# A change to a kernel

A Trainium2 kernel in Tile. Each change is traced through the code before it is run; then its result is given, and at the end why.

## The inputs

The reference program's inputs, by name, type and shape:

~~~text
x: float32 [1250, 768]
src: int32 [20000]
dst: int32 [20000]
L0_gnn_norm_g: float32 [768]
L0_gnn_norm_b: float32 [768]
L0_gnn_W1: float32 [768, 768]
L0_gnn_a_src1: float32 [4, 192]
L0_gnn_a_dst1: float32 [4, 192]
L0_gnn_b1: float32 [768]
L0_gnn_W2: float32 [768, 192]
L0_gnn_a_src2: float32 [2, 96]
L0_gnn_a_dst2: float32 [2, 96]
L0_gnn_b2: float32 [192]
L0_gnn_Wu: float32 [960, 768]
L0_gnn_bu: float32 [768]
L0_mix_w_qkv: float32 [768, 2304]
L0_mix_w_proj: float32 [768, 768]
L0_mix_b_proj: float32 [768]
L0_ffn_router_w: float32 [768, 8]
L0_ffn_w_gate: float32 [8, 768, 768]
L0_ffn_w_up: float32 [8, 768, 768]
L0_ffn_w_down: float32 [8, 768, 768]
L0_ffn_ws_gate: float32 [768, 384]
L0_ffn_ws_up: float32 [768, 384]
L0_ffn_ws_down: float32 [384, 768]
L0_ffn_sg_w: float32 [768, 1]
L0_ffn_sg_b: float32 [1]
~~~

## The kernel

This version passes the check below.

~~~python
from contextlib import ExitStack
import concourse.bass as bass
import concourse.tile as tile
from concourse import mybir
from concourse.masks import make_identity
from concourse._compat import with_exitstack
F32 = mybir.dt.float32
F16 = mybir.dt.float16
BF16 = mybir.dt.bfloat16
I16 = mybir.dt.int16
I32 = mybir.dt.int32
AF = mybir.ActivationFunctionType
ALU = mybir.AluOpType
AX = mybir.AxisListType
PSUM = bass.MemoryType.PSUM
P = 128
TP = 125
NT = 10
N = TP * NT
D = 768
KD = D // P
HALF = D // 2
CHUNKS = [(0, 375), (375, 375), (750, 500)]
EPS = 1e-5
SLOPE = 0.2
H1, C1 = 4, 192
H2, C2 = 2, 96
NH, HD = 12, 64
NPAIR = NH // 2
NE, HID, HS = 8, 768, 384
ECH = 160
BIG = 1.0e30
def part_bcast(ap, parts, n):
    return bass.AP(tensor=ap.tensor, offset=ap.offset, ap=[[0, parts], [1, n]])
@with_exitstack
def gps_block(ctx: ExitStack, tc: tile.TileContext, x, src, dst, norm_g, norm_b, W1, a_src1, a_dst1, b1,
              W2, a_src2, a_dst2, b2, Wu, bu, w_qkv, w_proj, b_proj, router_w, w_gate, w_up, w_down,
              ws_gate, ws_up, ws_down, sg_w, sg_b, out):
    nc = tc.nc
    const = ctx.enter_context(tc.tile_pool(name="const", bufs=1))
    big = ctx.enter_context(tc.tile_pool(name="big", bufs=1))
    acc = big.tile([TP, NT, D], F32, name="acc")
    x_t = x.rearrange("(t p) d -> p t d", p=TP)
    for t in range(NT):
        nc.sync.dma_start(acc[:, t, :], x_t[:, t, :])
    src_i = const.tile([TP, ECH], I32, name="src_i")
    dst_i = const.tile([TP, ECH], I32, name="dst_i")
    nc.scalar.dma_start(src_i, src.rearrange("(p c) -> p c", p=TP))
    nc.scalar.dma_start(dst_i, dst.rearrange("(p c) -> p c", p=TP))
    gcol = const.tile([P, KD], F32, name="gcol")
    bcol = const.tile([P, KD], F32, name="bcol")
    b1col = const.tile([C2, 2 * H1], F32, name="b1col")
    b2col = const.tile([C2, H2], F32, name="b2col")
    sgb = const.tile([TP, 1], F32, name="sgb")
    nc.scalar.dma_start(gcol, norm_g.rearrange("(k p) -> p k", p=P))
    nc.scalar.dma_start(bcol, norm_b.rearrange("(k p) -> p k", p=P))
    nc.scalar.dma_start(b1col, b1.rearrange("(k p) -> p k", p=C2))
    nc.scalar.dma_start(b2col, b2.rearrange("(k p) -> p k", p=C2))
    nc.scalar.dma_start(sgb, part_bcast(sg_b, TP, 1))
    ident = const.tile([P, P], F32, name="ident")
    make_identity(nc, ident)
    sel = const.tile([8, 8, P], F32, name="sel")
    nc.vector.tensor_copy(sel, ident[:8, :8, None].to_broadcast([8, 8, P]))
    pair_mask = const.tile([P, P], F32, name="pair_mask")
    nc.vector.memset(pair_mask, 0.0)
    nc.vector.memset(pair_mask[0:HD, 0:HD], 1.0)
    nc.vector.memset(pair_mask[HD:P, HD:P], 1.0)
    node = const.tile([TP, N], F16, name="node")
    nc.gpsimd.iota(node, pattern=[[1, N]], base=0, channel_multiplier=0, allow_small_or_imprecise_dtypes=True)
    rev = const.tile([TP, NT, NE], F32, name="rev")
    nc.gpsimd.iota(rev, pattern=[[0, NT], [-1, NE]], base=NE, channel_multiplier=0,
                   allow_small_or_imprecise_dtypes=True)
    src_f = const.tile([TP, ECH], F32, name="src_f")
    dst_f = const.tile([TP, ECH], F32, name="dst_f")
    nc.vector.tensor_copy(src_f, src_i)
    nc.vector.tensor_copy(dst_f, dst_i)
    def weights(dst_tile, w):
        nc.sync.dma_start(dst_tile, w.rearrange("(k p) f -> p k f", p=P))
    def normalize(pool, dst_tile, src_tile, name):
        st = pool.tile([TP, 2, 6], F32, name=f"{name}_st", tag="ln_st")
        for s in range(2):
            nc.vector.bn_stats(st[:, s, :], src_tile[:, s * HALF:(s + 1) * HALF])
        mv = pool.tile([TP, 2], F32, name=f"{name}_mv", tag="ln_mv")
        nc.vector.bn_aggr(mv, st)
        s = pool.tile([TP, 4], F32, name=f"{name}_s", tag="ln_s")
        ve, r, q, y = (s[:, i:i + 1] for i in range(4))
        nc.vector.tensor_scalar(ve, mv[:, 1:2], EPS, None, op0=ALU.add)
        nc.scalar.activation(r, ve, AF.Sqrt)
        nc.vector.reciprocal(y, r)
        nc.vector.tensor_mul(q, y, y)
        nc.vector.tensor_mul(q, q, ve)
        nc.vector.tensor_scalar(q, q, -0.5, 1.5, op0=ALU.mult, op1=ALU.add)
        nc.vector.tensor_mul(r, q, y)
        nc.vector.tensor_scalar(dst_tile, src_tile, mv[:, 0:1], r, op0=ALU.subtract, op1=ALU.mult)
    wpool = ctx.enter_context(tc.tile_pool(name="wpool", bufs=1))
    h1pool = ExitStack()
    h1p = h1pool.enter_context(tc.tile_pool(name="h1p", bufs=1))
    h1 = h1p.tile([TP, NT, H1, C1 + 1], F32, name="h1")
    s1 = h1p.tile([TP, NT, 2 * H1], F32, name="s1")
    nc.gpsimd.memset(h1[:, :, :, C1:C1 + 1], 1.0)
    xnpool = ExitStack()
    xnp = xnpool.enter_context(tc.tile_pool(name="xnp", bufs=1))
    xnT = xnp.tile([P, KD, N], F32, name="xnT")
    with tc.tile_pool(name="ph1", bufs=1) as p1, tc.tile_pool(name="ph1w", bufs=2) as p1w, \
            tc.tile_pool(name="ph1ps", bufs=2, space=PSUM) as ps:
        w1 = wpool.tile([P, KD, D], F32, name="w1", tag="w")
        weights(w1, W1)
        wu = p1.tile([P, KD, D], F32, name="wu")
        weights(wu, Wu[0:D, :])
        a1 = p1.tile([TP, 2, D], F32, name="a1")
        nc.scalar.dma_start(a1[:, 0, :], part_bcast(a_src1, TP, D))
        nc.scalar.dma_start(a1[:, 1, :], part_bcast(a_dst1, TP, D))
        bias = p1.tile([TP, 2, D], F32, name="bias")
        nc.scalar.dma_start(bias[:, 0, :], part_bcast(bu, TP, D))
        nc.scalar.dma_start(bias[:, 1, :], part_bcast(b_proj, TP, D))
        nc.gpsimd.tensor_add(bias[:, 0, :], bias[:, 0, :], bias[:, 1, :])
        xgT = p1.tile([P, KD, N], F32, name="xgT")
        for t in range(NT):
            tok = slice(t * TP, (t + 1) * TP)
            xn = p1w.tile([TP, D], F32, name="xn")
            normalize(p1w, xn, acc[:, t, :], f"ln1_{t}")
            nc.gpsimd.tensor_add(acc[:, t, :], acc[:, t, :], bias[:, 0, :])
            for k0 in range(0, KD, 3):
                pt = ps.tile([P, 3, TP], F32, name="pt", tag="tr")
                for k in range(3):
                    nc.tensor.transpose(pt[:, k, :], xn[:, (k0 + k) * P:(k0 + k + 1) * P], ident[:TP, :TP])
                nc.scalar.copy(xnT[:, k0:k0 + 3, tok], pt)
            xg = p1w.tile([TP, D], F32, name="xg")
            normalize(p1w, xg, xn, f"ln2_{t}")
            for k0 in range(0, KD, 3):
                pt = ps.tile([P, 3, TP], F32, name="ptg", tag="tr")
                for k in range(3):
                    nc.tensor.transpose(pt[:, k, :], xg[:, (k0 + k) * P:(k0 + k + 1) * P], ident[:TP, :TP])
                for k in range(3):
                    nc.scalar.activation(xgT[:, k0 + k, tok], pt[:, k, :], AF.Identity,
                                         bias=bcol[:, k0 + k:k0 + k + 1], scale=gcol[:, k0 + k:k0 + k + 1])
            ph = ps.tile([TP, 2, 512], F32, name="ph", tag="mm", bufs=3)
            for s in range(2):
                for k in range(KD):
                    nc.tensor.matmul(ph[:, s, :HALF], xgT[:, k, tok], w1[:, k, s * HALF:(s + 1) * HALF],
                                     start=(k == 0), stop=(k == KD - 1))
                nc.scalar.copy(h1[:, t, 2 * s:2 * s + 2, :C1],
                               ph[:, s, :HALF].rearrange("p (h c) -> p h c", h=2))
            for j in range(2):
                pr = p1w.tile([TP, H1, C1], F32, name="pr")
                nc.gpsimd.tensor_mul(pr, h1[:, t, :, :C1], a1[:, j, :].rearrange("p (h c) -> p h c", h=H1))
                nc.vector.tensor_reduce(s1[:, t, j * H1:(j + 1) * H1], pr, axis=AX.X, op=ALU.add)
            pu = ps.tile([TP, 2, 512], F32, name="pu", tag="mm", bufs=3)
            for s in range(2):
                for k in range(KD):
                    nc.tensor.matmul(pu[:, s, :HALF], xnT[:, k, tok], wu[:, k, s * HALF:(s + 1) * HALF],
                                     start=(k == 0), stop=(k == KD - 1))
            nc.vector.tensor_add(acc[:, t, :].rearrange("p (s d) -> p s d", s=2), pu[:, :, :HALF],
                                 acc[:, t, :].rearrange("p (s d) -> p s d", s=2))
    with tc.tile_pool(name="ph2", bufs=1) as p2, tc.tile_pool(name="ph2w", bufs=2) as p2w:
        wp = wpool.tile([P, KD, D], F32, name="wp", tag="w")
        weights(wp, w_proj)
        atT = p2.tile([P, NPAIR, N], F32, name="atT")
        def elu1(pool, dst_tile, ps_in, shape, tag):
            e = pool.tile(shape, F32, name=f"e_{tag}", tag=f"e_{tag}")
            nc.vector.tensor_scalar(e, ps_in, 0.0, None, op0=ALU.min)
            nc.scalar.activation(e, e, AF.Exp)
            nc.vector.scalar_tensor_tensor(dst_tile, ps_in, 0.0, e, op0=ALU.max, op1=ALU.add)
        with tc.tile_pool(name="ph2ps", bufs=2, space=PSUM) as ps:
            for pr in range(NPAIR):
                wq = p2w.tile([P, KD, 3, P], F32, name="wq")
                for j in range(3):
                    nc.sync.dma_start(wq[:, :, j, :], w_qkv[:, j * D + pr * P:j * D + (pr + 1) * P].rearrange(
                        "(k p) f -> p k f", p=P))
                pkv = ps.tile([P, P + 1], F32, name="pkv")
                for t in range(NT):
                    tok = slice(t * TP, (t + 1) * TP)
                    pp = ps.tile([TP, 2, P], F32, name="pp")
                    for k in range(KD):
                        nc.tensor.matmul(pp, xnT[:, k, tok], wq[:, k, 1:3, :], start=(k == 0), stop=(k == KD - 1))
                    ks = p2w.tile([TP, P], F32, name="ks", bufs=3)
                    elu1(p2w, ks, pp[:, 0, :], [TP, P], "k")
                    vs = p2w.tile([TP, P + 1], F32, name="vs", bufs=3)
                    nc.scalar.copy(vs[:, :P], pp[:, 1, :])
                    nc.gpsimd.memset(vs[:, P:P + 1], 1.0)
                    nc.tensor.matmul(pkv, ks, vs, start=(t == 0), stop=(t == NT - 1))
                kvs = p2w.tile([P, P + 1], F32, name="kvs")
                nc.scalar.copy(kvs, pkv)
                kvb = p2w.tile([P, 2, P], F32, name="kvb")
                nc.vector.tensor_mul(kvb[:, 0, :], kvs[:, :P], pair_mask)
                nc.vector.tensor_scalar(kvb[:, 1, :], pair_mask, kvs[:, P:P + 1], None, op0=ALU.mult)
                for c0, cw in CHUNKS:
                    pq = ps.tile([P, 512], F32, name="pq")
                    for k in range(KD):
                        nc.tensor.matmul(pq[:, :cw], wq[:, k, 0, :], xnT[:, k, c0:c0 + cw],
                                         start=(k == 0), stop=(k == KD - 1))
                    qs = p2w.tile([P, 512], F32, name="qs")
                    elu1(p2w, qs[:, :cw], pq[:, :cw], [P, cw], "q")
                    pn = ps.tile([P, 2, 512], F32, name="pn", bufs=1)
                    for j in range(2):
                        nc.tensor.matmul(pn[:, j, :cw], kvb[:, j, :], qs[:, :cw], start=True, stop=True)
                    z = p2w.tile([P, 512], F32, name="z")
                    nc.vector.reciprocal(z[:, :cw], pn[:, 1, :cw])
                    nc.vector.tensor_mul(atT[:, pr, c0:c0 + cw], pn[:, 0, :cw], z[:, :cw])
        with tc.tile_pool(name="ph2ps2", bufs=3, space=PSUM) as ps:
            for t in range(NT):
                tok = slice(t * TP, (t + 1) * TP)
                pu = ps.tile([TP, 2, 512], F32, name="pu2")
                for s in range(2):
                    for k in range(KD):
                        nc.tensor.matmul(pu[:, s, :HALF], atT[:, k, tok], wp[:, k, s * HALF:(s + 1) * HALF],
                                         start=(k == 0), stop=(k == KD - 1))
                nc.vector.tensor_add(acc[:, t, :].rearrange("p (s d) -> p s d", s=2), pu[:, :, :HALF],
                                     acc[:, t, :].rearrange("p (s d) -> p s d", s=2))
    xnpool.close()
    wsgu = wpool.tile([P, KD, 2, HS], F32, name="wsgu", tag="w")
    nc.sync.dma_start(wsgu[:, :, 0, :], ws_gate.rearrange("(k p) f -> p k f", p=P))
    nc.sync.dma_start(wsgu[:, :, 1, :], ws_up.rearrange("(k p) f -> p k f", p=P))
    with tc.tile_pool(name="graph", bufs=1) as gp:
        cntT = gp.tile([TP, NT, N], I16, name="cntT")
        absent = gp.tile([TP, NT, N], BF16, name="absent")
        with tc.tile_pool(name="oh", bufs=6) as ohp, tc.tile_pool(name="cnt", bufs=2) as cp, \
                tc.tile_pool(name="cntps", bufs=2, space=PSUM) as ps:
            for d0 in range(0, NT, 2):
                pc = [ps.tile([TP, 3, 512], F32, name=f"pc{i}", bufs=1) for i in range(2)]
                for c in range(ECH):
                    os_ = ohp.tile([TP, N], F16, name="os_")
                    nc.vector.tensor_scalar(os_, node, src_f[:, c:c + 1], None, op0=ALU.is_equal)
                    od = ohp.tile([TP, 2 * TP], F16, name="od")
                    nc.vector.tensor_scalar(od, node[:, d0 * TP:(d0 + 2) * TP], dst_f[:, c:c + 1], None,
                                            op0=ALU.is_equal)
                    for i in range(2):
                        for j, (c0, cw) in enumerate(CHUNKS):
                            nc.tensor.matmul(pc[i][:, j, :cw], od[:, i * TP:(i + 1) * TP], os_[:, c0:c0 + cw],
                                             start=(c == 0), stop=(c == ECH - 1))
                for i in range(2):
                    dt = d0 + i
                    cnt = cp.tile([TP, N], F32, name="cnt")
                    for j, (c0, cw) in enumerate(CHUNKS):
                        nc.scalar.copy(cnt[:, c0:c0 + cw], pc[i][:, j, :cw])
                    own = cnt[:, dt * TP:(dt + 1) * TP]
                    nc.gpsimd.tensor_add(own, own, ident[:TP, :TP])
                    nc.vector.tensor_scalar(absent[:, dt, :], cnt, 0.0, -BIG, op0=ALU.is_equal, op1=ALU.mult)
                    for st in range(0, NT, 4):
                        n = min(4, NT - st)
                        pt = ps.tile([TP, 4, TP], F32, name="ptc")
                        for k in range(n):
                            nc.tensor.transpose(pt[:, k, :], cnt[:, (st + k) * TP:(st + k + 1) * TP],
                                                ident[:TP, :TP])
                        nc.scalar.copy(cntT[:, st:st + n, dt * TP:(dt + 1) * TP], pt[:, :n, :])
        with tc.tile_pool(name="gat", bufs=1) as p3, tc.tile_pool(name="gatw", bufs=2) as pw, \
                tc.tile_pool(name="gatps", bufs=5, space=PSUM) as ps_a, \
                tc.tile_pool(name="gatps2", bufs=3, space=PSUM) as ps_m:
            w2 = p3.tile([C2, 2 * H1, H2 * C2], F32, name="w2")
            nc.sync.dma_start(w2, W2.rearrange("(k p) f -> p k f", p=C2))
            wub = p3.tile([C2, H2, D], F32, name="wub")
            nc.sync.dma_start(wub, Wu[D:D + H2 * C2, :].rearrange("(k p) f -> p k f", p=C2))
            a2 = p3.tile([TP, 2, H2 * C2], F32, name="a2")
            nc.scalar.dma_start(a2[:, 0, :], part_bcast(a_src2, TP, H2 * C2))
            nc.scalar.dma_start(a2[:, 1, :], part_bcast(a_dst2, TP, H2 * C2))
            h2 = p3.tile([TP, NT, H2, C2 + 1], F32, name="h2")
            s2 = p3.tile([TP, NT, 2 * H2], F32, name="s2")
            nc.gpsimd.memset(h2[:, :, :, C2:C2 + 1], 1.0)
            def rows(cols, n, name):
                r = p3.tile([8, N], F32, name=name, tag="rows")
                for j, (c0, cw) in enumerate(CHUNKS):
                    pt = ps_m.tile([P, 512], F32, name="m_row", tag="m")
                    for i in range(cw // TP):
                        nc.tensor.transpose(pt[:n, i * TP:(i + 1) * TP], cols[:, c0 // TP + i, :], ident[:TP, :TP])
                    nc.scalar.copy(r[:n, c0:c0 + cw], pt[:n, :cw])
                return r
            def spread(dst_tile, r, n, row, c0, cw):
                for o in range(0, cw, 500):
                    w = min(500, cw - o)
                    pt = ps_m.tile([P, 512], F32, name="m_spread", tag="m")
                    nc.tensor.matmul(pt[:TP, :w], sel[:n, row, :TP], r[:n, c0 + o:c0 + o + w], start=True, stop=True)
                    nc.scalar.copy(dst_tile[:, o:o + w], pt[:TP, :w])
            def gat(name, feats, sc, H, C, finish):
                srow = rows(sc[:, :, 0:H], H, f"{name}_srow")
                mx = p3.tile([TP, NT, H], F32, name=f"{name}_mx")
                for h in range(H):
                    ssb = pw.tile([TP, N], F32, name="ssb", bufs=1)
                    spread(ssb, srow, H, h, 0, N)
                    for dt in range(NT):
                        junk = pw.tile([TP, N], BF16, name="junk", bufs=1)
                        nc.vector.tensor_tensor_reduce(out=junk, in0=ssb, in1=absent[:, dt, :], scale=1.0,
                                                       scalar=-3.0e38, op0=ALU.add, op1=ALU.max,
                                                       accum_out=mx[:, dt, h:h + 1])
                sd = sc[:, :, H:2 * H]
                z = p3.tile([TP, NT, H], F32, name=f"{name}_z")
                nc.vector.tensor_add(z, mx, sd)
                em = p3.tile([TP, NT, H], F32, name=f"{name}_em")
                nc.vector.tensor_scalar(em, z, SLOPE, None, op0=ALU.mult)
                nc.vector.tensor_max(em, em, z)
                rc = p3.tile([TP, NT, 2 * H], F32, name=f"{name}_rc")
                nc.vector.tensor_sub(rc[:, :, 0:H], sd, em)
                nc.vector.tensor_scalar(z, sd, SLOPE, None, op0=ALU.mult)
                nc.vector.tensor_sub(rc[:, :, H:2 * H], z, em)
                ss02 = p3.tile([TP, NT, H], F32, name=f"{name}_ss02")
                nc.vector.tensor_scalar(ss02, sc[:, :, 0:H], SLOPE, None, op0=ALU.mult)
                rrow = rows(rc, 2 * H, f"{name}_rrow")
                W = N // 2
                for half in range(2):
                    for h in range(H):
                        r1 = pw.tile([TP, W], F32, name="r1")
                        spread(r1, rrow, 2 * H, h, half * W, W)
                        r2 = pw.tile([TP, W], F32, name="r2")
                        spread(r2, rrow, 2 * H, H + h, half * W, W)
                        pa = [ps_a.tile([TP, 512], F32, name="pa") for _ in range(NT // 2)]
                        for st in range(NT):
                            u = pw.tile([TP, W], F32, name="u", bufs=3)
                            nc.scalar.activation(u, r1, AF.Identity, bias=sc[:, st, h:h + 1])
                            v = pw.tile([TP, W], F32, name="v")
                            nc.gpsimd.tensor_scalar(v, r2, ss02[:, st, h:h + 1], 0.0, op0=ALU.add, op1=ALU.min)
                            nc.vector.scalar_tensor_tensor(u, u, 0.0, v, op0=ALU.min, op1=ALU.max)
                            nc.scalar.activation(u, u, AF.Exp)
                            nc.vector.tensor_mul(u, u, cntT[:, st, half * W:(half + 1) * W])
                            for i in range(NT // 2):
                                nc.tensor.matmul(pa[i][:, :C + 1], u[:, i * TP:(i + 1) * TP], feats[:, st, h, :],
                                                 start=(st == 0), stop=(st == NT - 1))
                        for i in range(NT // 2):
                            rd = pw.tile([TP, 1], F32, name="rd")
                            nc.vector.reciprocal(rd, pa[i][:, C:C + 1])
                            o = pw.tile([TP, C], F32, name="o")
                            nc.vector.tensor_scalar(o, pa[i][:, :C], rd, None, op0=ALU.mult)
                            finish(half * (NT // 2) + i, h, o)
            def finish1(t, h, o):
                pt = ps_m.tile([P, 512], F32, name="m_o", tag="m")
                for i in range(2):
                    nc.tensor.transpose(pt[:C2, i * TP:(i + 1) * TP], o[:, i * C2:(i + 1) * C2], ident[:TP, :TP])
                oT = pw.tile([C2, 2, TP], F32, name="oT")
                for i in range(2):
                    nc.scalar.activation(oT[:, i, :], pt[:C2, i * TP:(i + 1) * TP], AF.Identity,
                                         bias=b1col[:, 2 * h + i:2 * h + i + 1])
                pm = ps_m.tile([P, 512], F32, name="m_h2", tag="m")
                for i in range(2):
                    nc.tensor.matmul(pm[:TP, :H2 * C2], oT[:, i, :], w2[:, 2 * h + i, :], start=(i == 0), stop=(i == 1))
                pv = pm[:TP, :H2 * C2].rearrange("p (h c) -> p h c", h=H2)
                hv = h2[:, t, :, :C2]
                if h == 0:
                    nc.vector.tensor_copy(hv, pv)
                else:
                    nc.vector.tensor_add(hv, pv, hv)
            gat("g1", h1, s1, H1, C1, finish1)
            for t in range(NT):
                for j in range(2):
                    pr2 = pw.tile([TP, H2, C2], F32, name="pr2")
                    nc.gpsimd.tensor_mul(pr2, h2[:, t, :, :C2], a2[:, j, :].rearrange("p (h c) -> p h c", h=H2))
                    nc.vector.tensor_reduce(s2[:, t, j * H2:(j + 1) * H2], pr2, axis=AX.X, op=ALU.add)
            def finish2(t, h, o):
                pt = ps_m.tile([P, 512], F32, name="m_o2", tag="m")
                nc.tensor.transpose(pt[:C2, :TP], o, ident[:TP, :TP])
                oT = pw.tile([C2, TP], F32, name="oT2")
                nc.scalar.activation(oT, pt[:C2, :TP], AF.Identity, bias=b2col[:, h:h + 1])
                for s in range(2):
                    pm = ps_m.tile([P, 512], F32, name="m_u", tag="m")
                    nc.tensor.matmul(pm[:TP, :HALF], oT, wub[:, h, s * HALF:(s + 1) * HALF], start=True, stop=True)
                    av = acc[:, t, s * HALF:(s + 1) * HALF]
                    nc.vector.tensor_add(av, pm[:TP, :HALF], av)
            gat("g2", h2, s2, H2, C2, finish2)
    h1pool.close()
    fp = ctx.enter_context(tc.tile_pool(name="ffn", bufs=1))
    xfT = fp.tile([P, KD, N], F32, name="xfT")
    wsd = fp.tile([P, HS // P, D], F32, name="wsd")
    nc.sync.dma_start(wsd, ws_down.rearrange("(k p) f -> p k f", p=P))
    rw = fp.tile([P, KD, NE + 1], F32, name="rw")
    nc.scalar.dma_start(rw[:, :, 0:NE], router_w.rearrange("(k p) e -> p k e", p=P))
    nc.scalar.dma_start(rw[:, :, NE:NE + 1], sg_w.rearrange("(k p) e -> p k e", p=P))
    lg = fp.tile([TP, NT, NE + 1], F32, name="lg")
    gate = fp.tile([TP, NT, NE + 1], F32, name="gate")
    with tc.tile_pool(name="fln", bufs=2) as pw, tc.tile_pool(name="flnps", bufs=3, space=PSUM) as ps:
        for t in range(NT):
            tok = slice(t * TP, (t + 1) * TP)
            xf = pw.tile([TP, D], F32, name="xf")
            normalize(pw, xf, acc[:, t, :], f"ln3_{t}")
            for k0 in range(0, KD, 3):
                pt = ps.tile([P, 3, TP], F32, name="ptf")
                for k in range(3):
                    nc.tensor.transpose(pt[:, k, :], xf[:, (k0 + k) * P:(k0 + k + 1) * P], ident[:TP, :TP])
                nc.scalar.copy(xfT[:, k0:k0 + 3, tok], pt)
            pl = ps.tile([TP, NE + 1], F32, name="pl")
            for k in range(KD):
                nc.tensor.matmul(pl, xfT[:, k, tok], rw[:, k, :], start=(k == 0), stop=(k == KD - 1))
            nc.vector.tensor_copy(lg[:, t, :], pl)
        S3 = [TP, NT, NE]
        mx = pw.tile([TP, NT], F32, name="r_mx", bufs=1)
        nc.vector.tensor_reduce(mx, lg[:, :, 0:NE], axis=AX.X, op=ALU.max)
        pb = pw.tile(S3, F32, name="r_p", bufs=1)
        nc.vector.tensor_sub(pb, lg[:, :, 0:NE], mx[:, :, None].to_broadcast(S3))
        nc.scalar.activation(pb, pb, AF.Exp)
        nc.vector.tensor_reduce(mx, pb, axis=AX.X, op=ALU.add)
        nc.vector.reciprocal(mx, mx)
        nc.vector.tensor_mul(pb, pb, mx[:, :, None].to_broadcast(S3))
        top, hot = [], []
        for r in range(2):
            m = pw.tile([TP, NT], F32, name=f"r_m{r}", bufs=1)
            nc.vector.tensor_reduce(m, pb, axis=AX.X, op=ALU.max)
            o = pw.tile(S3, F32, name=f"r_o{r}", bufs=1)
            nc.vector.tensor_tensor(o, pb, m[:, :, None].to_broadcast(S3), ALU.is_equal)
            nc.vector.tensor_mul(o, o, rev)
            f = pw.tile([TP, NT], F32, name=f"r_f{r}", bufs=1)
            nc.vector.tensor_reduce(f, o, axis=AX.X, op=ALU.max)
            nc.vector.tensor_tensor(o, rev, f[:, :, None].to_broadcast(S3), ALU.is_equal)
            if r == 0:
                nc.vector.scalar_tensor_tensor(pb, o, -2.0, pb, op0=ALU.mult, op1=ALU.add)
            top.append(m)
            hot.append(o)
        den = pw.tile([TP, NT], F32, name="r_den", bufs=1)
        nc.vector.tensor_add(den, top[0], top[1])
        nc.vector.reciprocal(den, den)
        for r in range(2):
            nc.vector.tensor_mul(top[r], top[r], den)
            nc.vector.tensor_mul(hot[r], hot[r], top[r][:, :, None].to_broadcast(S3))
        nc.vector.tensor_add(hot[0], hot[0], hot[1])
        al = pw.tile([TP, NT], F32, name="r_al", bufs=1)
        nc.scalar.activation(al, lg[:, :, NE], AF.Sigmoid, bias=sgb)
        nc.vector.tensor_copy(gate[:, :, NE], al)
        nc.vector.tensor_scalar(al, al, -1.0, 1.0, op0=ALU.mult, op1=ALU.add)
        nc.vector.tensor_mul(gate[:, :, 0:NE], hot[0], al[:, :, None].to_broadcast(S3))
    out_t = out.rearrange("(t p) d -> p t d", p=TP)
    with tc.tile_pool(name="fw", bufs=1) as fw, tc.tile_pool(name="fs", bufs=3) as fs, \
            tc.tile_pool(name="fps", bufs=2, space=PSUM) as ps:
        def expert(e, wg, wu_, wd, nh, last):
            hT = fw.tile([P, nh, N], F32, name=f"hT_{e}", tag="hT")
            for c0, cw in CHUNKS:
                for f in range(nh):
                    pg = ps.tile([P, 512], F32, name="pg")
                    pu = ps.tile([P, 512], F32, name="pu3")
                    for pt, w in ((pg, wg), (pu, wu_)):
                        for k in range(KD):
                            nc.tensor.matmul(pt[:, :cw], w[:, k, f * P:(f + 1) * P], xfT[:, k, c0:c0 + cw],
                                             start=(k == 0), stop=(k == KD - 1))
                    sg = fs.tile([P, 512], F32, name="sg")
                    nc.scalar.activation(sg[:, :cw], pg[:, :cw], AF.Sigmoid)
                    nc.vector.tensor_mul(sg[:, :cw], sg[:, :cw], pg[:, :cw])
                    nc.vector.tensor_mul(hT[:, f, c0:c0 + cw], sg[:, :cw], pu[:, :cw])
            for t in range(NT):
                pd = ps.tile([TP, 2, 512], F32, name="pd")
                for s in range(2):
                    for f in range(nh):
                        nc.tensor.matmul(pd[:, s, :HALF], hT[:, f, t * TP:(t + 1) * TP],
                                         wd[:, f, s * HALF:(s + 1) * HALF], start=(f == 0), stop=(f == nh - 1))
                av = acc[:, t, :].rearrange("p (s d) -> p s d", s=2)
                nc.vector.scalar_tensor_tensor(av, pd[:, :, :HALF], gate[:, t, e:e + 1], av,
                                               op0=ALU.mult, op1=ALU.add)
                if last:
                    nc.sync.dma_start(out_t[:, t, :], acc[:, t, :])
        expert(NE, wsgu[:, :, 0, :], wsgu[:, :, 1, :], wsd, HS // P, False)
        for e in range(NE):
            wg = fw.tile([P, KD, HID], F32, name="wg")
            weights(wg, w_gate[e])
            wv = fw.tile([P, KD, HID], F32, name="wv")
            weights(wv, w_up[e])
            wd = fw.tile([P, KD, D], F32, name="wd")
            weights(wd, w_down[e])
            expert(e, wg, wv, wd, KD, e == NE - 1)
_G, _M, _F = "L0_gnn_", "L0_mix_", "L0_ffn_"
_INS = ["x", "src", "dst"] + [_G + n for n in (
    "norm_g", "norm_b", "W1", "a_src1", "a_dst1", "b1", "W2", "a_src2", "a_dst2", "b2", "Wu", "bu")] + [
    _M + n for n in ("w_qkv", "w_proj", "b_proj")] + [_F + n for n in (
        "router_w", "w_gate", "w_up", "w_down", "ws_gate", "ws_up", "ws_down", "sg_w", "sg_b")]
def kernel(**inputs):
    import numpy as _np
    import concourse.bacc as _bacc
    import concourse.tile as _tile
    from concourse.bass_utils import run_bass_kernel_spmd as _run
    nc = _bacc.Bacc("TRN2", target_bir_lowering=False, num_devices=1)
    arrays, args = {}, []
    for name in _INS:
        a = _np.ascontiguousarray(inputs[name])
        arrays[f"in_{name}_dram"] = a
        args.append(nc.dram_tensor(f"in_{name}_dram", a.shape, mybir.dt.from_np(a.dtype), kind="ExternalInput").ap())
    args.append(nc.dram_tensor("out_0_dram", (N, D), F32, kind="ExternalOutput").ap())
    with _tile.TileContext(nc) as tc:
        gps_block(tc, *args)
    r = _run(nc, [arrays], core_ids=[0])
    return r.results[0]["out_0_dram"]
~~~

## The check

Each version is built for the chip and then run in the instruction-level simulator with its race detector on. The run must end, and the outputs must be finite and agree with the reference within bounds. A version can fail by a data race, a semaphore race, a deadlock, NaN or inf, wrong values, a read of memory that it has not written, or a refusal by the build. The simulator fills memory that was never written with NaN and refuses most reads of bytes that still belong to an earlier tile. Tile gives a tile its slot at its first write; tiles of one tag take their slots in the order in which the code first writes them, while other ready work may be reordered; a deadlock over slots is found when the kernel is built.

## Change 1, to the kernel above

~~~diff
--- before.py
+++ after.py
@@ -29,6 +29,9 @@
 NPAIR = NH // 2
 NE, HID, HS = 8, 768, 384
 ECH = 160
+NSURE = -(-2 * N // P)
+NBLK = (2 * N + NE * (P - 1)) // P
+NSLOT = NBLK * P
 BIG = 1.0e30
 def part_bcast(ap, parts, n):
     return bass.AP(tensor=ap.tensor, offset=ap.offset, ap=[[0, parts], [1, n]])
@@ -67,9 +70,6 @@
     nc.vector.memset(pair_mask[HD:P, HD:P], 1.0)
     node = const.tile([TP, N], F16, name="node")
     nc.gpsimd.iota(node, pattern=[[1, N]], base=0, channel_multiplier=0, allow_small_or_imprecise_dtypes=True)
-    rev = const.tile([TP, NT, NE], F32, name="rev")
-    nc.gpsimd.iota(rev, pattern=[[0, NT], [-1, NE]], base=NE, channel_multiplier=0,
-                   allow_small_or_imprecise_dtypes=True)
     src_f = const.tile([TP, ECH], F32, name="src_f")
     dst_f = const.tile([TP, ECH], F32, name="dst_f")
     nc.vector.tensor_copy(src_f, src_i)
@@ -355,18 +355,51 @@
             gat("g2", h2, s2, H2, C2, finish2)
     h1pool.close()
     fp = ctx.enter_context(tc.tile_pool(name="ffn", bufs=1))
-    xfT = fp.tile([P, KD, N], F32, name="xfT")
-    wsd = fp.tile([P, HS // P, D], F32, name="wsd")
+    dram = ctx.enter_context(tc.tile_pool(name="slots", bufs=1, space=bass.MemoryType.DRAM))
+    xs = dram.tile([NSLOT, D], F32, name="xs")
+    ys = dram.tile([NSLOT, D], F32, name="ys")
+    xs_b = xs.rearrange("(b p) d -> b p d", p=P)
+    ys_b = ys.rearrange("(b p) d -> b p d", p=P)
+    g2 = fp.tile([TP, NT, 2], F32, name="g2")
+    al = fp.tile([TP, NT], F32, name="al")
+    slot = fp.tile([TP, 2, NT], I32, name="slot")
+    blk = fp.tile([TP, NBLK + 1], I32, name="blk")
+    xpool = ctx.enter_context(tc.tile_pool(name="xpool", bufs=1))
+    wa = ctx.enter_context(tc.tile_pool(name="wa", bufs=1))
+    sh = ExitStack()
+    shp = sh.enter_context(tc.tile_pool(name="shared", bufs=1))
+    xfT = shp.tile([P, KD, N], F32, name="xfT")
+    wsd = shp.tile([P, HS // P, D], F32, name="wsd")
     nc.sync.dma_start(wsd, ws_down.rearrange("(k p) f -> p k f", p=P))
-    rw = fp.tile([P, KD, NE + 1], F32, name="rw")
-    nc.scalar.dma_start(rw[:, :, 0:NE], router_w.rearrange("(k p) e -> p k e", p=P))
-    nc.scalar.dma_start(rw[:, :, NE:NE + 1], sg_w.rearrange("(k p) e -> p k e", p=P))
-    lg = fp.tile([TP, NT, NE + 1], F32, name="lg")
-    gate = fp.tile([TP, NT, NE + 1], F32, name="gate")
-    with tc.tile_pool(name="fln", bufs=2) as pw, tc.tile_pool(name="flnps", bufs=3, space=PSUM) as ps:
+    with tc.tile_pool(name="fln", bufs=2) as pw, tc.tile_pool(name="flnps", bufs=2, space=PSUM) as ps:
+        rw = pw.tile([P, KD, NE + 1], F32, name="rw", bufs=1)
+        nc.scalar.dma_start(rw[:, :, 0:NE], router_w.rearrange("(k p) e -> p k e", p=P))
+        nc.scalar.dma_start(rw[:, :, NE:NE + 1], sg_w.rearrange("(k p) e -> p k e", p=P))
+        lg = pw.tile([TP, NT, NE + 1], F32, name="lg", bufs=1)
+        zero = pw.tile([P, D], F32, name="zero", bufs=1)
+        nc.gpsimd.memset(zero, 0.0)
+        for j in range(NBLK):
+            nc.sync.dma_start(xs_b[j], zero)
+        for j in range(NSURE, NBLK):
+            nc.sync.dma_start(ys_b[j], zero)
+        tri = pw.tile([TP, 2, TP], F32, name="tri", bufs=1)
+        nc.gpsimd.memset(tri, 1.0)
+        nc.gpsimd.affine_select(out=tri[:, 0, :], in_=tri[:, 0, :], compare_op=ALU.is_gt, fill=0.0,
+                                base=0, pattern=[[1, TP]], channel_multiplier=-1)
+        steps = pw.tile([TP, NE, NT], F32, name="steps", bufs=1)
+        nc.gpsimd.iota(steps, pattern=[[0, NE], [P, NT]], base=0, channel_multiplier=0,
+                       allow_small_or_imprecise_dtypes=True)
+        jb = pw.tile([TP, NBLK, NE], F32, name="jb", bufs=1)
+        nc.gpsimd.iota(jb, pattern=[[1, NBLK], [0, NE]], base=0, channel_multiplier=0,
+                       allow_small_or_imprecise_dtypes=True)
+        rev = pw.tile([TP, NT, NE], F32, name="rev", bufs=1)
+        nc.gpsimd.iota(rev, pattern=[[0, NT], [-1, NE]], base=NE, channel_multiplier=0,
+                       allow_small_or_imprecise_dtypes=True)
+        xfs = []
         for t in range(NT):
             tok = slice(t * TP, (t + 1) * TP)
-            xf = pw.tile([TP, D], F32, name="xf")
+            xf = pw.tile([TP, D], F32, name="xf", bufs=NT)
+            xfs.append(xf)
             normalize(pw, xf, acc[:, t, :], f"ln3_{t}")
             for k0 in range(0, KD, 3):
                 pt = ps.tile([P, 3, TP], F32, name="ptf")
@@ -400,55 +433,151 @@
                 nc.vector.scalar_tensor_tensor(pb, o, -2.0, pb, op0=ALU.mult, op1=ALU.add)
             top.append(m)
             hot.append(o)
+        both = pw.tile(S3, F32, name="both", bufs=1)
+        nc.vector.tensor_add(both, hot[0], hot[1])
+        pc = ps.tile([TP, 2, NT, NE], F32, name="pc", bufs=1)
+        for i in range(2):
+            nc.tensor.matmul(pc[:, i], tri[:, i, :], both, start=True, stop=True)
+        seen = pw.tile([TP, NT + 1, NE], F32, name="seen", bufs=1)
+        nc.vector.memset(seen[:, 0, :], 0.0)
+        for t in range(NT):
+            nc.vector.tensor_add(seen[:, t + 1, :], pc[:, 1, t, :], seen[:, t, :])
+        cmp = pw.tile([TP, NE, NT], F32, name="cmp", bufs=1)
+        nc.vector.tensor_tensor(cmp, seen[:, NT, :, None].to_broadcast([TP, NE, NT]), steps, ALU.is_gt)
+        nb = pw.tile([TP, NE], F32, name="nb", bufs=1)
+        nc.vector.tensor_reduce(nb, cmp, axis=AX.X, op=ALU.add)
+        sb = pw.tile([TP, NE + 1], F32, name="sb", bufs=1)
+        nc.vector.memset(sb[:, 0:1], 0.0)
+        for e in range(NE):
+            nc.vector.tensor_add(sb[:, e + 1:e + 2], sb[:, e:e + 1], nb[:, e:e + 1])
+        ends = pw.tile([TP, NBLK, NE], F32, name="ends", bufs=1)
+        nc.vector.tensor_tensor(ends, jb, sb[:, None, 1:NE + 1].to_broadcast([TP, NBLK, NE]), ALU.is_ge)
+        be = pw.tile([TP, NBLK + 1], F32, name="be", bufs=1)
+        nc.vector.tensor_reduce(be[:, 0:NBLK], ends, axis=AX.X, op=ALU.add)
+        nc.vector.tensor_scalar(be[:, 0:NBLK], be[:, 0:NBLK], float(NE - 1), None, op0=ALU.min)
+        nc.vector.tensor_copy(be[:, NBLK:NBLK + 1], sb[:, NE:NE + 1])
+        nc.vector.tensor_copy(blk, be)
+        first = pw.tile(S3, F32, name="first", bufs=1)
+        nc.vector.scalar_tensor_tensor(first, sb[:, None, 0:NE].to_broadcast(S3), float(P), seen[:, 0:NT, :],
+                                       op0=ALU.mult, op1=ALU.add)
+        nc.vector.tensor_add(first, first, pc[:, 0])
+        at = pw.tile([TP, 2, NT], F32, name="at", bufs=1)
+        for r in range(2):
+            pick = pw.tile(S3, F32, name="pick")
+            nc.vector.tensor_mul(pick, hot[r], first)
+            nc.vector.tensor_reduce(at[:, r, :], pick, axis=AX.X, op=ALU.add)
+        nc.vector.tensor_copy(slot, at)
+        for t in range(NT):
+            for r in range(2):
+                nc.gpsimd.indirect_dma_start(
+                    out=xs, out_offset=bass.IndirectOffsetOnAxis(ap=slot[:, r, t:t + 1], axis=0),
+                    in_=xfs[t], in_offset=None, bounds_check=NSLOT - 1, oob_is_err=False)
         den = pw.tile([TP, NT], F32, name="r_den", bufs=1)
         nc.vector.tensor_add(den, top[0], top[1])
         nc.vector.reciprocal(den, den)
+        nc.scalar.activation(al, lg[:, :, NE], AF.Sigmoid, bias=sgb)
+        rest = pw.tile([TP, NT], F32, name="rest", bufs=1)
+        nc.vector.tensor_scalar(rest, al, -1.0, 1.0, op0=ALU.mult, op1=ALU.add)
+        nc.vector.tensor_mul(den, den, rest)
         for r in range(2):
-            nc.vector.tensor_mul(top[r], top[r], den)
-            nc.vector.tensor_mul(hot[r], hot[r], top[r][:, :, None].to_broadcast(S3))
-        nc.vector.tensor_add(hot[0], hot[0], hot[1])
-        al = pw.tile([TP, NT], F32, name="r_al", bufs=1)
-        nc.scalar.activation(al, lg[:, :, NE], AF.Sigmoid, bias=sgb)
-        nc.vector.tensor_copy(gate[:, :, NE], al)
-        nc.vector.tensor_scalar(al, al, -1.0, 1.0, op0=ALU.mult, op1=ALU.add)
-        nc.vector.tensor_mul(gate[:, :, 0:NE], hot[0], al[:, :, None].to_broadcast(S3))
-    out_t = out.rearrange("(t p) d -> p t d", p=TP)
-    with tc.tile_pool(name="fw", bufs=1) as fw, tc.tile_pool(name="fs", bufs=3) as fs, \
-            tc.tile_pool(name="fps", bufs=2, space=PSUM) as ps:
-        def expert(e, wg, wu_, wd, nh, last):
-            hT = fw.tile([P, nh, N], F32, name=f"hT_{e}", tag="hT")
-            for c0, cw in CHUNKS:
-                for f in range(nh):
-                    pg = ps.tile([P, 512], F32, name="pg")
-                    pu = ps.tile([P, 512], F32, name="pu3")
-                    for pt, w in ((pg, wg), (pu, wu_)):
-                        for k in range(KD):
-                            nc.tensor.matmul(pt[:, :cw], w[:, k, f * P:(f + 1) * P], xfT[:, k, c0:c0 + cw],
-                                             start=(k == 0), stop=(k == KD - 1))
-                    sg = fs.tile([P, 512], F32, name="sg")
-                    nc.scalar.activation(sg[:, :cw], pg[:, :cw], AF.Sigmoid)
-                    nc.vector.tensor_mul(sg[:, :cw], sg[:, :cw], pg[:, :cw])
-                    nc.vector.tensor_mul(hT[:, f, c0:c0 + cw], sg[:, :cw], pu[:, :cw])
-            for t in range(NT):
-                pd = ps.tile([TP, 2, 512], F32, name="pd")
+            nc.vector.tensor_mul(g2[:, :, r], top[r], den)
+    with tc.tile_pool(name="sact", bufs=2) as fs, tc.tile_pool(name="sps", bufs=2, space=PSUM) as ps:
+        nh = HS // P
+        for c0, cw in CHUNKS:
+            hT = fs.tile([P, nh, 512], F32, name="hTs")
+            for f in range(nh):
+                pg = ps.tile([P, 512], F32, name="pg")
+                pu = ps.tile([P, 512], F32, name="pu3")
+                for pt, i in ((pg, 0), (pu, 1)):
+                    for k in range(KD):
+                        nc.tensor.matmul(pt[:, :cw], wsgu[:, k, i, f * P:(f + 1) * P], xfT[:, k, c0:c0 + cw],
+                                         start=(k == 0), stop=(k == KD - 1))
+                sg = fs.tile([P, 512], F32, name="sgs")
+                nc.scalar.activation(sg[:, :cw], pg[:, :cw], AF.Sigmoid)
+                nc.vector.tensor_mul(sg[:, :cw], sg[:, :cw], pg[:, :cw])
+                nc.vector.tensor_mul(hT[:, f, :cw], sg[:, :cw], pu[:, :cw])
+            for t in range(c0 // TP, (c0 + cw) // TP):
+                o = t * TP - c0
+                pd = ps.tile([TP, 2, 512], F32, name="pds")
                 for s in range(2):
                     for f in range(nh):
-                        nc.tensor.matmul(pd[:, s, :HALF], hT[:, f, t * TP:(t + 1) * TP],
-                                         wd[:, f, s * HALF:(s + 1) * HALF], start=(f == 0), stop=(f == nh - 1))
+                        nc.tensor.matmul(pd[:, s, :HALF], hT[:, f, o:o + TP],
+                                         wsd[:, f, s * HALF:(s + 1) * HALF], start=(f == 0), stop=(f == nh - 1))
                 av = acc[:, t, :].rearrange("p (s d) -> p s d", s=2)
-                nc.vector.scalar_tensor_tensor(av, pd[:, :, :HALF], gate[:, t, e:e + 1], av,
+                nc.vector.scalar_tensor_tensor(av, pd[:, :, :HALF], al[:, t:t + 1], av, op0=ALU.mult, op1=ALU.add)
+    sh.close()
+    wb = ctx.enter_context(tc.tile_pool(name="wb", bufs=1))
+    with tc.tile_pool(name="fw", bufs=1) as fw, tc.tile_pool(name="fps", bufs=1, space=PSUM) as ps:
+        n_blk = nc.values_load(blk[0:1, NBLK:NBLK + 1], min_val=0, max_val=NBLK)
+        two = range(2)
+        ws = [[(wa, wb)[i].tile([P, KD, D], F32, name=f"w{n}{i}") for n in "gud"] for i in two]
+        xin = [xpool.tile([P, D], F32, name=f"xin{i}") for i in two]
+        xTs = [fw.tile([P, KD, P], F32, name=f"xT{i}") for i in two]
+        hs = [fw.tile([P, D], F32, name=f"h{i}") for i in two]
+        hTs = [fw.tile([P, KD, P], F32, name=f"hT{i}") for i in two]
+        yo = [fw.tile([P, D], F32, name=f"y{i}") for i in two]
+        ptr = [ps.tile([P, 3, P], F32, name=f"ptr{i}") for i in two]
+        pgs = [ps.tile([P, 512], F32, name=f"pgb{i}") for i in two]
+        pus = [ps.tile([P, 512], F32, name=f"pub{i}") for i in two]
+        pd = ps.tile([P, 2, 512], F32, name="pdb")
+        def fetch(j):
+            if j >= NBLK:
+                return
+            e = nc.sync.value_load(blk[0:1, j:j + 1], min_val=0, max_val=NE - 1)
+            for t, w in zip(ws[j % 2], (w_gate, w_up, w_down)):
+                nc.sync.dma_start(t, w[bass.ds(e, 1)].rearrange("o (k p) f -> p (o k) f", p=P))
+            nc.sync.dma_start(xin[j % 2], xs_b[j])
+        def turned(dst, src):
+            for i in two:
+                for k in range(3):
+                    nc.tensor.transpose(ptr[i][:, k, :], src[:, (3 * i + k) * P:(3 * i + k + 1) * P], ident)
+                nc.scalar.copy(dst[:, 3 * i:3 * i + 3, :], ptr[i])
+        def up(j):
+            xT, h = xTs[j % 2], hs[j % 2]
+            turned(xT, xin[j % 2])
+            for s in two:
+                half = slice(s * HALF, (s + 1) * HALF)
+                for pt, w in ((pgs[s], ws[j % 2][0]), (pus[s], ws[j % 2][1])):
+                    for k in range(KD):
+                        nc.tensor.matmul(pt[:, :HALF], xT[:, k, :], w[:, k, half], start=(k == 0), stop=(k == KD - 1))
+                nc.scalar.activation(h[:, half], pgs[s][:, :HALF], AF.Sigmoid)
+                nc.vector.tensor_mul(h[:, half], h[:, half], pgs[s][:, :HALF])
+                nc.vector.tensor_mul(h[:, half], h[:, half], pus[s][:, :HALF])
+        def down(j):
+            hT, y = hTs[j % 2], yo[j % 2]
+            turned(hT, hs[j % 2])
+            for s in two:
+                for k in range(KD):
+                    nc.tensor.matmul(pd[:, s, :HALF], hT[:, k, :], ws[j % 2][2][:, k, s * HALF:(s + 1) * HALF],
+                                     start=(k == 0), stop=(k == KD - 1))
+            nc.vector.tensor_copy(y.rearrange("p (s d) -> p s d", s=2), pd[:, :, :HALF])
+            nc.scalar.dma_start(ys_b[j], y)
+        fetch(0)
+        fetch(1)
+        up(0)
+        for j in range(1, NSURE):
+            up(j)
+            down(j - 1)
+            fetch(j + 1)
+        down(NSURE - 1)
+        with ExitStack() as deeper:
+            for j in range(NSURE, NBLK):
+                deeper.enter_context(tc.If(n_blk > j))
+                fetch(j + 1)
+                up(j)
+                down(j)
+    out_t = out.rearrange("(t p) d -> p t d", p=TP)
+    with tc.tile_pool(name="comb", bufs=4) as cb:
+        for t in range(NT):
+            for r in range(2):
+                y = cb.tile([TP, D], F32, name="yg")
+                nc.gpsimd.indirect_dma_start(
+                    out=y, out_offset=None, in_=ys,
+                    in_offset=bass.IndirectOffsetOnAxis(ap=slot[:, r, t:t + 1], axis=0),
+                    bounds_check=NSLOT - 1, oob_is_err=False)
+                nc.vector.scalar_tensor_tensor(acc[:, t, :], y, g2[:, t, r:r + 1], acc[:, t, :],
                                                op0=ALU.mult, op1=ALU.add)
-                if last:
-                    nc.sync.dma_start(out_t[:, t, :], acc[:, t, :])
-        expert(NE, wsgu[:, :, 0, :], wsgu[:, :, 1, :], wsd, HS // P, False)
-        for e in range(NE):
-            wg = fw.tile([P, KD, HID], F32, name="wg")
-            weights(wg, w_gate[e])
-            wv = fw.tile([P, KD, HID], F32, name="wv")
-            weights(wv, w_up[e])
-            wd = fw.tile([P, KD, D], F32, name="wd")
-            weights(wd, w_down[e])
-            expert(e, wg, wv, wd, KD, e == NE - 1)
+            nc.sync.dma_start(out_t[:, t, :], acc[:, t, :])
 _G, _M, _F = "L0_gnn_", "L0_mix_", "L0_ffn_"
 _INS = ["x", "src", "dst"] + [_G + n for n in (
     "norm_g", "norm_b", "W1", "a_src1", "a_dst1", "b1", "W2", "a_src2", "a_dst2", "b2", "Wu", "bu")] + [
~~~

### Trace

**Step 1. Hunks in order.**
- Constants: NSURE, NBLK, NSLOT.
- `rev` moves from `const` to `fln`.
- New pools `slots` (DRAM: `xs`, `ys`), `xpool`, `wa`, `shared`. `xfT` and `wsd` move to `shared`; `rw` and `lg` to `fln`; `gate` goes. `xf` gets bufs=NT. Zero fills, `tri`, `steps` and `jb` are added.
- Routing arithmetic: `both`, `pc`, `seen`, `cmp`, `nb`, `sb`, `ends`, `be`, `blk`, `first`, `at`, `slot`, then 20 indirect scatters into `xs`, then `al` and `g2`.
- The shared expert has its own loop over CHUNKS; `sh` closes.
- The block expert loop has fixed double buffers, 20 unconditional blocks and 7 under nested `tc.If`.
- The combine step gathers `ys` and writes `out`.

**Step 2. Constants.** 2N = 2500, so NSURE = ceil(2500/128) = 20. NBLK = (2500 + 1016)//128 = 27 and NSLOT = 3456. Each expert's block count is at most (n+127)/128, so the total is at most 27; it is at least ceil(2500/128) = 20. Thus the 20 unconditional blocks are always real ones and `max_val=NBLK` holds.

**Step 3. Are the ranks right?** `affine_select` keeps 1 where m − p > 0, so `tri[:,0,:]` as lhsT sums over tokens p < m: an exclusive prefix. `tri[:,1,:]` is all ones: the tile total on every partition. The two matmuls share the bank of `pc` (160 fp32, 640 bytes), and the second `start=True` clears the bits of the first. The Trainium skill's PSUM page says that clears bits and not data; each group is one matmul over its own columns, so nothing accumulates afterwards. `seen[:,0]` is memset, and `seen[:,t+1]` adds one PSUM input to one SBUF input, which is legal.

**Step 4. Blocks and slots.** `steps` is 0, 128, …, 1152. An expert gets at most 1250 tokens, and 1250 > 1152 gives 10 blocks, so NT = 10 columns suffice. `sb` is a running sum from a memset zero. `ends` counts experts with j ≥ sb[e+1], giving the owner of block j; unused blocks yield 8, clipped to 7, inside `max_val=NE - 1`. `first` = 128·sb + seen + rank, and `hot[r]` is one-hot because `rev` is distinct per expert. The slots are distinct integers below 3456, exact in fp32. The old lines that multiplied `hot` by the weights are gone, so `hot` is still 0/1 when `pick` reads it.

**Step 5. Gate values.** Formerly a selected expert got top/(top0+top1)·(1−al) and the shared expert got al. Now `den` = (1/sum)·`rest`, `g2` = top·den, and the shared loop uses `al`. These match. `al` is no longer overwritten by 1−al, since `rest` takes that.

**Step 6. Space.** Persistent: const about 10.3 kB, acc 30720, w 18432, together about 59.5 kB. During routing: ffn 0.3 kB, xin 6144, wa 55296, shared 30000 + 9216, fln about 41.4 kB (xf 30720, zero 3072, tri 1000, jb 864, ends 864, the rest small). The sum is about 202 kB against about 208 KiB, a margin near 11 kB. During the blocks: 59.5 + 0.3 + 6.1 + 2·55.3 + eight 3072-byte tiles (24.6) is about 201 kB. Both fit.

**Step 7. PSUM.** `flnps`: ptf 2, pl 2, pc 1 = 5 banks. `sps`: pg 2, pu3 2, pds 2·2 = 8. `fps`: ptr 2, pgb 2, pub 2, pdb 2 = 8. Every matmul output stays in one bank (384 or 128 columns). All fit.

**Step 8. Is every DRAM byte written before its read?** `xs` gets zeros in all 27 blocks before the 20 scatters, so padding rows are zero and give y = 0. `ys` blocks 20..26 are zeroed and blocks 0..19 are written by `down`. The combine gathers only assigned slots. Could the sync zero fill overtake the gpsimd scatter? Both go through tiles of a pool, so access history adds the waits; `xs_b` is a view of the same tensor. Scatter pairs name the whole of `xs`, and their actual rows are disjoint.

**Step 9. Double buffer, by hand.** fetch(0), fetch(1), up(0). At j=1: up(1), down(0), fetch(2) into set 0, whose last reader, down(0), stands earlier. At j=10: up(10), down(9), fetch(11) into set 1, after down(9). At j=19: up(19), down(18), fetch(20) into set 0; then down(19) on set 1. First `If`: fetch(21) overwrites set 1 after down(19); up(20), down(20) use set 0. Last, j=26: fetch(27) returns, up(26) reads set 0, filled by fetch(26) at the level above. Each body runs only if all outer ones ran, so its inputs exist. With n_blk = 20, block 20 is fetched and unused, harmlessly.

**Step 10. Deadlock over slots?** Tiles in `wb` take space left by `shared` and the activation pools, whose readers are all earlier. fetch(1) may hold the sync queue until then, but nothing in the shared loop needs a later sync DMA: `wsd` is loaded near the start. Ten `xf` tiles share ten slots, so none waits for its own scatter. The single `ptr`, `pgs`, `pus` and `pd` are reused in code order, each read by ScalarE or VectorE before its next write. No cycle appears.

**Step 11. Operands and the dynamic DMA.** `w[bass.ds(e,1)]` rearranged to `p (o k) f`: the stride of o is 768·768 = 6·(128·768), so the merge is regular, and the offset is a register on the issuing sync engine. Destination [P, 6, 768] matches. The DMAs touch DRAM and SBUF only; indirect ones go from gpsimd, as the Trainium skill's DMA page requires. Gpsimd work here (memset, iota, affine_select) touches no PSUM. `first` + `pc[:,0]` has one PSUM input.

**Step 12. Control flow.** Twenty-seven `value_load`s on sync plus `n_blk` on all engines need registers; if loads run far ahead of their DMAs, pressure grows. Register allocation sits below the printed lines, and the Trainium skill does not say how many there are. Seven nested Ifs read and write tiles from outside; Tile schedules each as a unit. No printed line breaks this, so it remains a residual risk only.

**Step 13. Weighing.** Indices, values, space, initialisation and buffer reuse all hold. The riskiest new access is the conditional traffic: `ys_b[j]` written under `If` and gathered later, closed by the zero fill `for j in range(NSURE, NBLK)` and the tracked DRAM tile. Remaining doubt is the builder's handling of the nested Ifs and registers. The forecast is a pass.

Verdict before the run: it passes the check (chance of passing: 75 in 100).

### Result

The version passed the check. It also gave the right result on a Trainium2 chip.

## Why change 1 passed

A near version deadlocked:

~~~text
DeadlockException: Deadlock detected!
Tile wg_16403 (needed by I-16393, BassTileConditionalBlock from kernel.py::569) is waiting for a slot of tag 'wg' (without tag= or offset=, a tile's tag is its name) of pool 'wa' (bufs=1); all of that tag's slots are held by wg_16267.
If the tiles on a line above must be live at the same time, raise bufs= for their tag or give some of them another tag.
  line 603, in kernel: with _tile.TileContext(nc) as tc:
~~~

From that version to this one (the hunks that bear on the fault; one other is left out):

~~~diff
--- before.py
+++ after.py
@@ -365,13 +365,6 @@
     slot = fp.tile([TP, 2, NT], I32, name="slot")
     blk = fp.tile([TP, NBLK + 1], I32, name="blk")
-    xpool = ctx.enter_context(tc.tile_pool(name="xpool", bufs=2))
+    xpool = ctx.enter_context(tc.tile_pool(name="xpool", bufs=1))
     wa = ctx.enter_context(tc.tile_pool(name="wa", bufs=1))
-    def block_weights(pool, j, e):
-        ts = []
-        for name, w in (("g", w_gate), ("u", w_up), ("d", w_down)):
-            t = pool.tile([P, KD, D], F32, name=f"w{name}")
-            nc.sync.dma_start(t, w[bass.ds(e, 1)].rearrange("o (k p) f -> p (o k) f", p=P))
-            ts.append(t)
-        return ts
     sh = ExitStack()
     shp = sh.enter_context(tc.tile_pool(name="shared", bufs=1))
@@ -513,46 +508,46 @@
     sh.close()
     wb = ctx.enter_context(tc.tile_pool(name="wb", bufs=1))
-    with tc.tile_pool(name="fw", bufs=2) as fw, tc.tile_pool(name="fps", bufs=1, space=PSUM) as ps:
+    with tc.tile_pool(name="fw", bufs=1) as fw, tc.tile_pool(name="fps", bufs=1, space=PSUM) as ps:
         n_blk = nc.values_load(blk[0:1, NBLK:NBLK + 1], min_val=0, max_val=NBLK)
-        ws, xin = {}, {}
+        two = range(2)
+        ws = [[(wa, wb)[i].tile([P, KD, D], F32, name=f"w{n}{i}") for n in "gud"] for i in two]
+        xin = [xpool.tile([P, D], F32, name=f"xin{i}") for i in two]
+        xTs = [fw.tile([P, KD, P], F32, name=f"xT{i}") for i in two]
+        hs = [fw.tile([P, D], F32, name=f"h{i}") for i in two]
+        hTs = [fw.tile([P, KD, P], F32, name=f"hT{i}") for i in two]
+        yo = [fw.tile([P, D], F32, name=f"y{i}") for i in two]
+        ptr = [ps.tile([P, 3, P], F32, name=f"ptr{i}") for i in two]
+        pgs = [ps.tile([P, 512], F32, name=f"pgb{i}") for i in two]
+        pus = [ps.tile([P, 512], F32, name=f"pub{i}") for i in two]
+        pd = ps.tile([P, 2, 512], F32, name="pdb")
         def fetch(j):
             if j >= NBLK:
                 return
             e = nc.sync.value_load(blk[0:1, j:j + 1], min_val=0, max_val=NE - 1)
-            ws[j] = block_weights((wa, wb)[j % 2], j, e)
-            xin[j] = xpool.tile([P, D], F32, name="xin")
-            nc.sync.dma_start(xin[j], xs_b[j])
+            for t, w in zip(ws[j % 2], (w_gate, w_up, w_down)):
+                nc.sync.dma_start(t, w[bass.ds(e, 1)].rearrange("o (k p) f -> p (o k) f", p=P))
+            nc.sync.dma_start(xin[j % 2], xs_b[j])
+        def turned(dst, src):
+            for i in two:
+                for k in range(3):
+                    nc.tensor.transpose(ptr[i][:, k, :], src[:, (3 * i + k) * P:(3 * i + k + 1) * P], ident)
+                nc.scalar.copy(dst[:, 3 * i:3 * i + 3, :], ptr[i])
         def up(j):
-            xT = fw.tile([P, KD, P], F32, name="xT")
-            for k0 in range(0, KD, 3):
-                pt = ps.tile([P, 3, P], F32, name="ptx", tag="tr", bufs=2)
-                for k in range(3):
-                    nc.tensor.transpose(pt[:, k, :], xin[j][:, (k0 + k) * P:(k0 + k + 1) * P], ident)
-                nc.scalar.copy(xT[:, k0:k0 + 3, :], pt)
-            h = fw.tile([P, D], F32, name="h")
-            wg, wu_, _ = ws[j]
-            for s in range(2):
+            xT, h = xTs[j % 2], hs[j % 2]
+            turned(xT, xin[j % 2])
+            for s in two:
                 half = slice(s * HALF, (s + 1) * HALF)
-                pg = ps.tile([P, 512], F32, name="pgb", bufs=2)
-                pu = ps.tile([P, 512], F32, name="pub", bufs=2)
-                for pt, w in ((pg, wg), (pu, wu_)):
+                for pt, w in ((pgs[s], ws[j % 2][0]), (pus[s], ws[j % 2][1])):
                     for k in range(KD):
                         nc.tensor.matmul(pt[:, :HALF], xT[:, k, :], w[:, k, half], start=(k == 0), stop=(k == KD - 1))
-                nc.scalar.activation(h[:, half], pg[:, :HALF], AF.Sigmoid)
-                nc.vector.tensor_mul(h[:, half], h[:, half], pg[:, :HALF])
-                nc.vector.tensor_mul(h[:, half], h[:, half], pu[:, :HALF])
-            return h
-        def down(j, h):
-            hT = fw.tile([P, KD, P], F32, name="hT")
-            for k0 in range(0, KD, 3):
-                pt = ps.tile([P, 3, P], F32, name="pth", tag="tr", bufs=2)
-                for k in range(3):
-                    nc.tensor.transpose(pt[:, k, :], h[:, (k0 + k) * P:(k0 + k + 1) * P], ident)
-                nc.scalar.copy(hT[:, k0:k0 + 3, :], pt)
-            y = fw.tile([P, D], F32, name="y")
-            pd = ps.tile([P, 2, 512], F32, name="pdb")
-            for s in range(2):
+                nc.scalar.activation(h[:, half], pgs[s][:, :HALF], AF.Sigmoid)
+                nc.vector.tensor_mul(h[:, half], h[:, half], pgs[s][:, :HALF])
+                nc.vector.tensor_mul(h[:, half], h[:, half], pus[s][:, :HALF])
+        def down(j):
+            hT, y = hTs[j % 2], yo[j % 2]
+            turned(hT, hs[j % 2])
+            for s in two:
                 for k in range(KD):
-                    nc.tensor.matmul(pd[:, s, :HALF], hT[:, k, :], ws[j][2][:, k, s * HALF:(s + 1) * HALF],
+                    nc.tensor.matmul(pd[:, s, :HALF], hT[:, k, :], ws[j % 2][2][:, k, s * HALF:(s + 1) * HALF],
                                      start=(k == 0), stop=(k == KD - 1))
             nc.vector.tensor_copy(y.rearrange("p (s d) -> p s d", s=2), pd[:, :, :HALF])
@@ -560,16 +555,16 @@
         fetch(0)
         fetch(1)
-        h = up(0)
+        up(0)
         for j in range(1, NSURE):
-            nxt = up(j)
-            down(j - 1, h)
+            up(j)
+            down(j - 1)
             fetch(j + 1)
-            h = nxt
-        down(NSURE - 1, h)
+        down(NSURE - 1)
         with ExitStack() as deeper:
             for j in range(NSURE, NBLK):
                 deeper.enter_context(tc.If(n_blk > j))
                 fetch(j + 1)
-                down(j, up(j))
+                up(j)
+                down(j)
     out_t = out.rearrange("(t p) d -> p t d", p=TP)
     with tc.tile_pool(name="comb", bufs=4) as cb:
~~~

The version holds because no tile asks for a slot inside a conditional. The riskiest place is the tail, `deeper.enter_context(tc.If(n_blk > j))`, where seven conditionals nest and each contains the next. Tile schedules an `If` as a discrete unit, and a tile's release depends on all its accessors.

`ws = [[(wa, wb)[i].tile(...)...] for i in two]` makes each weight tile once. `fetch(0)` and `fetch(1)` write the two sets first, outside any conditional. Later fetches rewrite `ws[j % 2]` and `xin[j % 2]`, so only ordering after earlier readers is needed. The activations and PSUM tiles are likewise fixed pairs or singles, first written outside.

The near version called `block_weights` in every `fetch`, making a new tile of tag `wg` with `bufs=1`. Its message has a `BassTileConditionalBlock` needing `wg_16403` while `wg_16267` holds the only slot of tag `wg` in `wa`. The message does not give block numbers. Likely the holder is block 20's tile, read inside the outermost `If`, and the needed one is block 22's, made in the conditional nested within it: the nested one cannot start without a slot that only the outermost one's completion frees.

The deciding rule comes from Tile's unit scheduling together with the message. The near version's build failed, so it gave no program for a chip.

The trace in hindsight. Step 9 decided most of it: the two weight sets and their rewrites recount correctly through blocks 0 to 26. Step 12 noted that Tile schedules each `If` as a unit, but step 10, which asked about slots, did not join that to the fact that no tile is first written inside an `If`; the closing reason for the near version's fault is therefore missing.

Step 10 is false in "The single `ptr`, `pgs`, `pus` and `pd`": the first three are two tiles each (`for i in two`), as step 7 counts; only `pd` is single.

Step 7 is false in "(384 or 128 columns)": the shared loop's gate and up matmuls write `cw`, 375 or 500 columns, those into `pc` write 80 and those into `pl` write 9. All are at most 512 fp32 and start at a bank's first column, but for the second into `pc`, which covers columns 80 to 159, and the second and third transposes into each `ptf` and `ptr` tile, which end by column 384, so its conclusion that each output stays in one bank stands.

Step 12 left registers to unseen lines. The result settles that doubt and the nested conditionals for this build, and the chip run gave the right result.

To carry over. When a change puts pool tiles under nested `tc.If`, check whether any tile is first written inside a conditional while the only slot of its tag is held by a tile last read inside the same outermost conditional. Tiles first written before it and then rewritten avoid that demand.
